# A change to a kernel

A Trainium2 kernel in raw Bass. Each change is traced through the code before it is run; then its result is given, and at the end why.

## The inputs

From the reference program:

~~~python
kernel_name = 'mk_macaron_d1_jaxref_r8_27e66d'
~~~

The reference program's inputs, by name, type and shape:

~~~text
L0_attn_x: float32 [8, 256, 256]
L0_attn_w_q: float32 [256, 256]
L0_attn_w_k: float32 [256, 256]
L0_attn_w_v: float32 [256, 256]
L0_attn_w_o: float32 [256, 256]
L0_attn_gate: float32 [1]
L0_attn_memories: float32 [4, 256, 256]
L0_attn_memory_norms: float32 [4, 256]
L0_ffn_w_gate: float32 [256, 64]
L0_ffn_w_shared_up: float32 [256, 128]
L0_ffn_w_shared_down: float32 [64, 256]
L0_ffn_w_up: float32 [64, 256, 64]
L0_ffn_w_down: float32 [64, 32, 256]
~~~

## The kernel

This version passes the check below. Parts that the changes do not touch are left out, as marked.

~~~python
from contextlib import ExitStack, contextmanager
import concourse.bass as bass
from concourse import mybir
F32 = mybir.dt.float32
BF16 = mybir.dt.bfloat16
U32 = mybir.dt.uint32
ALU = mybir.AluOpType
ACT = mybir.ActivationFunctionType
AX = mybir.AxisListType
P = 128
B, T, C = 8, 256, 256
N = B * T
NT = N // P
CC = C // P
E, H, HS = 64, 32, 64
TOPK, CAP = 6, 128
EG = 4
NG = E // EG
META = E + 1
ROW = C + META
SLOTS = E * CAP
# ... lines 22 to 27 stand in the diff
MEM = 4
QUAD = 32
# ... lines 30 to 34 left out
def need(eng, sem, count):
    if not (isinstance(count, int) and count <= 0):
        eng.wait_ge(sem, count)
class Own:
    def __init__(self, eng, sem):
        self.eng, self.sem, self.base, self.n = eng, sem, 0, 0
    def mark(self, ins):
        ins.then_inc(self.sem, 1)
        self.n += 1
    def settle(self):
        self.eng.wait_ge(self.sem, self.base + self.n)
    def link(self, ins):
        self.mark(ins)
        self.settle()
    @contextmanager
    def loop(self, start, end, per):
        total = self.base + self.n
        with self.eng.Fori(start, end) as i:
            self.base, self.n = i * per + (total - start * per), 0
            yield i
            assert self.n == per, (self.n, per)
        self.base, self.n = total + (end - start) * per, 0
def program(nc, x_in, w_tok, w_shared_down, w_up, w_down, w_q, w_k, w_v, w_o, memories, norms, gate, thirds, out, table, acc, layers=2, attention=True):
    ctx = ExitStack()
    with ctx:
        def sb(name, shape, dt=F32):
            return ctx.enter_context(nc.sbuf_tensor(name, shape, dt))
        def sem(name):
            return ctx.enter_context(nc.semaphore(name))
        bank = [ctx.enter_context(nc.psum_tensor(f"bank{i}", [P, 512], F32)) for i in range(8)]
        ident = sb("ident", [P, P])
        identb = sb("identb", [P, P], BF16)
        before = sb("before", [P, P], BF16)
        ones = sb("ones", [P, P], BF16)
        expert_no = sb("expert_no", [P, E])
        slot_end = sb("slot_end", [P, E])
        over_row = sb("over_row", [P, NT * TOPK])
        zrow = sb("zrow", [P, ROW])
        minus_half = sb("minus_half", [P, NT])
        wtok = sb("wtok", [P, CC, 2 * HS + E])
        wsd = sb("wsd", [HS, C])
        wup = sb("wup", [P, CC, E, 2 * H])
        wdn = sb("wdn", [P, NG, C])
        X = sb("X", [P, NT, C])
        st = sb("st", [P, NT, 6])
        mean = sb("mean", [P, NT])
        dev = sb("dev", [P, NT])
        ve = sb("ve", [P, NT])
        rstd = sb("rstd", [P, NT])
        rows = sb("rows", [P, NT, ROW])
        xT = sb("xT", [P, 2, CC * P])
        en = sb("en", [P, 2, E])
        tg = sb("tg", [P, 2, HS])
        sg = sb("sg", [P, 2, E + 2])
        sh1 = sb("sh1", [P, HS])
        sh = sb("sh", [P, 2, HS])
        shT = sb("shT", [HS, 2, P])
# ... lines 92 to 94 left out
        mask = sb("mask", [P, 2, E], BF16)
        chosen = sb("chosen", [P, E], BF16)
        end_of = sb("end_of", [P, 2, E])
        fits = sb("fits", [P, E])
# ... lines 99 to 104 stand in the diff
        meta = [sb(f"meta{u}", [P, EG, META]) for u in range(2)]
        xdT_both = sb("xdT", [P, 2, CC, EG * P])
# ... lines 107 to 110 left out
        ysb_both = sb("ysb", [P, 2, EG, C])
        ysb = [ysb_both[:, u] for u in range(2)]
        fin2, fin3 = ([m.rearrange("p (t c) -> p t c", c=C) for m in
# ... lines 114 to 119 stand in the diff
        gt = sb("gt", [P, 4])
        mean_w = sb("mean_w", [P, P])
# ... lines 122 to 124 left out
        qT = sb("qT", [P, CC * T])
        kT = sb("kT", [P, CC * T])
# ... lines 127 to 152 left out
        dve_own = sem("dve_own")
        var_ready, rstd_ready = sem("var_ready"), sem("rstd_ready")
        xn_ready, xT_psum, xT_ready, proj_ready, e_ready, tg_ready = (
            sem("xn_ready"), sem("xT_psum"), sem("xT_ready"), sem("proj_ready"), sem("e_ready"), sem("tg_ready"))
        sh_ready, mask_ready, weights_ready = sem("sh_ready"), sem("mask_ready"), sem("weights_ready")
        empty_set, table_set, ids_set = sem("empty_set"), sem("table_set"), sem("ids_set")
        chosen_ready, slot_psum, slot_ready, shT_psum, shT_ready = (
            sem("chosen_ready"), sem("slot_psum"), sem("slot_ready"), sem("shT_psum"), sem("shT_ready"))
        shd_psum, x_shared = sem("shd_psum"), sem("x_shared")
        row_ready, dispatched, meta_ready, idx_ready = sem("row_ready"), sem("dispatched"), sem("meta_ready"), sem("idx_ready")
# ... lines 163 to 168 left out
        acc_set = [sem(f"acc_set{r}") for r in range(EG)]
        acc_done = [sem(f"acc_done{r}") for r in range(EG)]
        fin_loaded = [sem(f"fin_loaded{c}") for c in range(4)]
        summed, stored = sem("summed"), sem("stored")
        aw_loaded, gate_exp, gate_ready = sem("aw_loaded"), sem("gate_exp"), sem("gate_ready")
        xn2_ready, xT2_psum, xT2_ready = sem("xn2_ready"), sem("xT2_psum"), sem("xT2_ready")
        q_psum, q_ready, k_psum, k_ready, v_psum, v_ready = (
            sem("q_psum"), sem("q_ready"), sem("k_psum"), sem("k_ready"), sem("v_psum"), sem("v_ready"))
        expq_ready, sigma_ready = sem("expq_ready"), sem("sigma_ready")
        pool_own = sem("pool_own")
        thirds_ready, thirds_stored = sem("thirds_ready"), sem("thirds_stored")
        stacked = [sem("stacked0"), sem("stacked1")]
        raw_psum, raw_ready, rel_psum, rel_ready, wm_ready = (
            sem("raw_psum"), sem("raw_ready"), sem("rel_psum"), sem("rel_ready"), sem("wm_ready"))
# ... lines 183 to 193 stand in the diff
        def _(sp):
            x_t = x_in.rearrange("(t p) c -> p t c", p=P)
# ... lines 196 to 198 left out
            acc_t = [a[0:N, :].rearrange("(t p) c -> p t c", p=P) for a in acc]
            sp.dma_start(X[:], x_t).then_inc(x_loaded, 16)
            sp.dma_start(wtok[:], w_tok).then_inc(tok_loaded, 16)
            sp.dma_start(wsd[:], w_shared_down).then_inc(tok_loaded, 16)
            sp.wait_ge(empty_set, 2)
            for c in range(8):
                sp.dma_start(slots_t[:, 8 * c:8 * c + 8, :], empty.to_broadcast([P, 8, ROW])).then_inc(table_set, 16)
            sp.dma_start(wup[:], w_up).then_inc(w_loaded, 16)
            sp.dma_start(wdn[:], w_down).then_inc(w_loaded, 16)
# ... lines 208 to 227 stand in the diff
                sp.wait_ge(dispatched, 16 * TOPK * NT * (f + 1))
                load_group(0, 0)
                load_group(0, 1)
                with sp.Fori(1, NG // 2) as i:
                    for u in range(2):
                        sp.wait_ge(t1_psum, 2 * i + (u - 1 + NG * f))
                        sp.wait_ge(meta_ready, 2 * i + (u - 1 + NG * f))
# ... lines 235 to 245 left out
            def stack(b, u):
                for w, (name, slots) in enumerate(((QS, Q_SLOTS), (KS, K_SLOTS))):
# ... lines 248 to 252 left out
                    for k in range(3):
                        sp.dma_start(thirds[u, w, k].rearrange("(c p) t -> p c t", p=P),
                                     part[w][:, k, :].rearrange("p (c t) -> p c t", c=CC)).then_inc(thirds_stored, 16)
                    sp.wait_ge(thirds_stored, (2 * b + w + 1) * 48)
                    if not u_first(b):
                        sp.wait_ge(s_psum, (b - 1) * UNITS)
                    for s_, k in enumerate(slots):
                        sp.dma_start(name[u][HD * s_:HD * s_ + HD, :, :],
                                     thirds[u, w, k].rearrange("(h d) t -> d h t", d=HD)).then_inc(stacked[u], 16)
# ... lines 262 to 274 stand in the diff
                    attention_()
            for c in range(4):
                sp.wait_ge(summed, 4 * (layers - 1) + c + 1)
                tiles = slice(4 * c, 4 * c + 4)
                sp.dma_start(out_t[:, tiles, :], X[:, tiles, :]).then_inc(stored, 16)
            sp.wait_ge(stored, 64)
        @block.gpsimd
        def _(pool):
            g = nc.gpsimd
            g.memset(zrow[:, 0:ROW - 1], 0.0).then_inc(empty_set, 1)
            g.iota(zrow[:, ROW - 1:ROW], [[0, 1]], base=N, channel_multiplier=1,
                   allow_small_or_imprecise_dtypes=True).then_inc(empty_set, 1)
# ... lines 287 to 296 left out
            for m, step, base in ((expert_no, 1, 0), (slot_end, CAP, CAP)):
                g.iota(m[:], [[step, E]], base=base, channel_multiplier=0,
                       allow_small_or_imprecise_dtypes=True).then_inc(const_set, 1)
            g.iota(over_row[:], [[P, NT * TOPK]], base=SLOTS + 1, channel_multiplier=1,
                   allow_small_or_imprecise_dtypes=True).then_inc(const_set, 1)
            pool.wait_ge(const_set, 10)
            g.affine_select(out=before[:], in_=before[:], compare_op=ALU.is_gt, fill=0.0, base=0,
                            pattern=[[1, P]], channel_multiplier=-1).then_inc(const_ready, 1)
            for m in (ident, identb):
                g.affine_select(out=m[:], in_=m[:], compare_op=ALU.not_equal, fill=1.0, base=0,
                                pattern=[[-1, P]], channel_multiplier=1).then_inc(const_ready, 1)
            pool.wait_ge(pool_own, 1)
            g.affine_select(out=causal[:], in_=causal[:], compare_op=ALU.is_ge, fill=-1e9, base=0,
                            pattern=[[0, 4], [-1, P]], channel_multiplier=1).then_inc(const_ready, 1)
            computed = [0]
            def reciprocal_deviations(t0, t1):
# ... lines 313 to 334 stand in the diff
                            pool.wait_ge(idx_ready, gi + NG * f + 1)
                            pool.wait_ge(ya_ready, gi + NG * f + 1)
                        if e == 2:
                            pool.wait_ge(yb_ready, gi + NG * f + 1)
                        if gi > 0:
                            pool.wait_ge(acc_done[e], gi * 16 + ADDS * f)
                        g.indirect_dma_start(out=acc[e][:, :],
                                             out_offset=bass.IndirectOffsetOnAxis(IDX[:, EG * gi + e:EG * gi + e + 1], 0),
                                             in_=ysb[gi % 2][:, e, :], in_offset=None, compute_op=ALU.add)\
                         .then_inc(acc_done[e], 16)
            def thirds_of(src, ready, w, b):
                pool.wait_ge(ready, b + 1)
                if not (isinstance(b, int) and b == 0):
                    pool.wait_ge(thirds_stored, b * 96 - 48 + 48 * w)
                base = 1 + 8 * b + 4 * w
                g.tensor_copy(part[w][:, 0, :], src[:]).then_inc(pool_own, 1)
                pool.wait_ge(pool_own, base + 1)
                g.tensor_tensor(rest[w][:], src[:], part[w][:, 0, :], ALU.subtract).then_inc(pool_own, 1)
                pool.wait_ge(pool_own, base + 2)
                g.tensor_copy(part[w][:, 1, :], rest[w][:]).then_inc(pool_own, 1)
                pool.wait_ge(pool_own, base + 3)
                g.tensor_tensor(rest[w][:], rest[w][:], part[w][:, 1, :], ALU.subtract).then_inc(pool_own, 1)
                pool.wait_ge(pool_own, base + 4)
# ... lines 358 to 368 stand in the diff
                    attention_()
        @block.scalar
        def _(act):
# ... lines 372 to 390 stand in the diff
                    if not last:
# ... lines 392 to 400 stand in the diff
                step(HALF - 1, 1, last=True)
                def copy_xd(i, u):
# ... lines 403 to 405 left out
                    a.activation(meta[u][:], xg[u][:, :, C:ROW], ACT.Copy).then_inc(meta_ready, 1)
                    act.wait_ge(t0_psum, 2 * i + u + NG * f + 1)
                    a.activation(xdT[u][:, 0, :], bank[0][:], ACT.Copy).then_inc(xd0_ready, 1)
# ... lines 409 to 464 left out
            def copy_xT2(b):
                act.wait_ge(xT2_psum, b + 1)
                a.activation(xT2[:].rearrange("p c t -> p (c t)"), bank[7][:], ACT.Copy).then_inc(xT2_ready, 1)
            def copy_v(b, u):
                act.wait_ge(v_psum, b + 1)
                a.activation(V[u][:, :, :, 0:HD], bank[6][:].rearrange("p (t h d) -> p t h d", t=2, h=NHEAD), ACT.Copy)\
                 .then_inc(v_ready, 1)
            def copy_o(b):
# ... lines 473 to 479 stand in the diff
                    if n == 2:
                        act.wait_ge(rel_ready, b + 1)
# ... lines 482 to 491 stand in the diff
                    if n == 4 and not last:
# ... lines 493 to 498 stand in the diff
                copy_xT2(0)
# ... lines 500 to 507 stand in the diff
                copy_o(B - 1)
                act.wait_ge(mixT_psum, B)
                a.activation(mixT[:].rearrange("p c t -> p (c t)"), bank[7][:], ACT.Copy).then_inc(mixT_ready, 1)
# ... lines 511 to 515 left out
        def _(dve):
            v = nc.vector
            own = Own(dve, dve_own)
# ... lines 519 to 525 stand in the diff
                own.link(v.tensor_tensor(ve[:, t], st[:, t, 2], st[:, t, 5], ALU.add))
                own.mark(v.tensor_scalar(mean[:, t], mean[:, t], 0.5, None, ALU.mult))
                own.mark(v.tensor_scalar(ve[:, t], ve[:, t], 1.0 / C, LN_EPS, ALU.mult, ALU.add))
                own.link(v.scalar_tensor_tensor(dev[:, t], dev[:, t], 0.25, dev[:, t], ALU.mult, ALU.mult))
                v.tensor_tensor(ve[:, t], ve[:, t], dev[:, t], ALU.add).then_inc(var_ready, 1)
# ... lines 531 to 538 left out
            dve.wait_ge(x_loaded, 16)
            with own.loop(0, NT, 1) as t:
# ... lines 541 to 557 stand in the diff
                    own.link(v.reciprocal(sg[:, u, 0:E], sg[:, u, 0:E]))
                    dve.wait_ge(tg_ready, s + 1)
                    own.mark(v.scalar_tensor_tensor(sh1[:], tg[:, u, :], 1.0, proj[:, HS:2 * HS], ALU.add, ALU.mult))
                    own.link(v.max(top8[:], sg[:, u, 0:E]))
                    v.tensor_tensor(sh[:, u, :], proj[:, 0:HS], sh1[:], ALU.mult).then_inc(sh_ready, 1)
                    own.mark(v.reduce_sum(ssum[:, 0:1], top8[:, 0:TOPK], AX.X))
                    own.link(v.memset(top8[:, TOPK:8], -1.0))
                    own.mark(v.reciprocal(ssum[:, 1:2], ssum[:, 0:1]))
                    own.link(v.match_replace(rep[:], top8[:], sg[:, u, :], -1.0))
                    v.tensor_tensor(mask[:, u, :], rep[:, 0:E], sg[:, u, 0:E], ALU.is_lt).then_inc(mask_ready, 1)
                    own.link(v.tensor_scalar(ssum[:, 2:3], ssum[:, 1:2], 0.25, None, ALU.mult))
                    dve.wait_ge(mask_ready, s + 1)
                    own.mark(v.tensor_tensor(end_of[:, u, :], slot_end[:], mask[:, u, :], ALU.mult))
                    v.scalar_tensor_tensor(rows[:, bass.ds(2 * i + u, 1), C:C + E].rearrange("p o c -> p (o c)"),
                                           sg[:, u, 0:E], ssum[:, 2:3], mask[:, u, :],
# ... lines 573 to 579 stand in the diff
                    own.link(v.scalar_tensor_tensor(key[:], at, 1.0, fits[:], ALU.add, ALU.mult))
                    v.tensor_tensor(chosen[:], chosen[:], mask[:, u, :], ALU.add).then_inc(chosen_ready, 1)
                    own.link(v.max(key8[:], key[:]))
                    own.link(v.scalar_tensor_tensor(over[:], key8[:, 0:TOPK], 0.0, over_row[:, bass.ds(TOPK * t, TOPK)],
                                                    ALU.is_equal, ALU.mult))
                    v.scalar_tensor_tensor(slot[:, bass.ds(t, 1), :].rearrange("p o k -> p (o k)"), key8[:, 0:TOPK], -1.0,
                                           over[:], ALU.add, ALU.add).then_inc(slot_ready, 1)
# ... lines 587 to 599 stand in the diff
                    add_shared(i, 0)
                    normalise(i + 1, 1)
# ... lines 602 to 716 left out
            def finalise(b):
# ... lines 718 to 723 left out
                for t in range(2):
                    w = rl[:, t, :].rearrange("p (h o) -> p h o", o=1).to_broadcast([P, NHEAD, HD])
                    own.mark(v.tensor_tensor(mix[:, t, :].rearrange("p (h d) -> p h d", h=NHEAD), o[t][:, :, 0:HD], w,
                                             ALU.mult))
# ... lines 728 to 733 stand in the diff
                v.tensor_tensor(x2, x2, bank[7][:].rearrange("p (t c) -> p t c", t=2), ALU.add).then_inc(wo_used, 1)
# ... lines 735 to 741 stand in the diff
                    if n or not first:
                        copy_pt(U - 1, (n - 1) % UNITS)
                    if n == 2 and not first:
                        finalise(b - 1)
                    if n == 0:
                        raws(b)
                        if not last:
                            normalise2(b + 1)
                    if n == 1:
                        rels(b)
                    if n == 3 and not last:
                        sigmas(b + 1, 1 - u)
                    if n == 4:
# ... lines 755 to 778 stand in the diff
                    attention_()
        @block.tensor
        def _(pe):
            m = nc.tensor
            pe.wait_ge(const_ready, 9)
# ... lines 784 to 790 stand in the diff
                    last.then_inc(xT_psum, 1)
                    pe.wait_ge(xT_ready, s + 1)
                    for c in range(CC):
                        last = m.matmul(bank[2 + u][:, 0:2 * HS + E], xT[:, u, P * c:P * c + P], wtok[:, c, :],
                                        start=(c == 0), stop=(c == CC - 1))
# ... lines 796 to 818 stand in the diff
                    project(i + 1, 1)
                    turn(i + 1, 0)
# ... lines 821 to 910 left out
            def turn_o(b):
                pe.wait_ge(OT_ready, 2 * b + 2)
                for t in range(2):
# ... lines 914 to 919 stand in the diff
                for c in range(CC):
                    for t in range(2):
# ... lines 922 to 978 left out
            def out_job(b):
                pe.wait_ge(mixT_ready, b + 1)
                for t in range(2):
                    for c in range(CC):
# ... lines 983 to 989 stand in the diff
                    if n == 0:
                        raw_job(b, u)
                    if n == 1:
                        rel_job(b)
                    if n or not first:
# ... lines 995 to 1002 stand in the diff
                        out_job(b - 1)
                    if 7 <= n < 11:
                        mem_job(b, u, n - 7, last)
                    if n >= 2:
                        values(b, u, n - 2)
                    elif not first:
                        values(b - 1, 1 - u, n + UNITS - 2)
            def attention_():
                pe.wait_ge(aw_loaded, 112)
                turn_x(0)
# ... lines 1013 to 1020 stand in the diff
                turn_p(UNITS * B - 1, UNITS - 1)
# ... lines 1022 to 1027 stand in the diff
                moe(f)
                if attention and f == 0:
                    attention_()
def kernel(L0_attn_x, L0_attn_w_q, L0_attn_w_k, L0_attn_w_v, L0_attn_w_o, L0_attn_gate, L0_attn_memories,
# ... lines 1032 to 1055 left out
    table = nc.dram_tensor("table", (TABLE, ROW), F32, kind="Internal").ap()
    acc = [nc.dram_tensor(f"acc{r}", (DUMP, C), F32, kind="Internal").ap() for r in range(EG)]
# ... lines 1058 to 1061 left out
~~~

## The check

Each version is built for the chip and then run in the instruction-level simulator with its race detector on. The run must end, and the outputs must be finite and agree with the reference within bounds. A version can fail by a data race, a semaphore race, a deadlock, NaN or inf, wrong values, a read of memory that it has not written, or a refusal by the build. The simulator fills memory that was never written with NaN and refuses most reads of bytes that still belong to an earlier tile.

## Change 1, to the kernel above

~~~diff
--- before.py
+++ after.py
@@ -22,6 +22,10 @@
 TABLE = SLOTS + TOPK * N
 DUMP = N + P
 HALF = NT // 2
+EARLY = NT - 4
+FIRST = (0, EARLY)
+SHIFT = NT - EARLY
+CHOSEN0 = (1, NT + 2 + EARLY // 2 - EARLY)
 LN_EPS = 1e-5
 NHEAD = 16
 HD = C // NHEAD
@@ -99,6 +103,14 @@
         key = sb("key", [P, E])
         key8 = sb("key8", [P, 8])
         over = sb("over", [P, TOPK])
+        sh1p = sb("sh1p", [P, 2, HS])
+        top8p = sb("top8p", [P, 2, 8])
+        repp = sb("repp", [P, 2, E + 2])
+        ssump = sb("ssump", [P, 3, 2])
+        fitsp = sb("fitsp", [P, 2, E])
+        keyp = sb("keyp", [P, 2, E])
+        key8p = sb("key8p", [P, 2, 8])
+        overp = sb("overp", [P, 2, TOPK])
         slot = sb("slot", [P, NT, TOPK], U32)
         IDX = sb("IDX", [P, E], U32)
         xg = [sb(f"xg{u}", [P, EG, ROW]) for u in range(2)]
@@ -114,6 +126,8 @@
                        (flat[:, 0:4 * C], flat[:, 4 * C:8 * C])] for flat in
                       (ysb_both[:].rearrange("p u e c -> p (u e c)"), xdT_both[:].rearrange("p u c s -> p (u c s)")))
         fin = rows[:].rearrange("p t c -> p (t c)")[:, 0:NT * C].rearrange("p (t c) -> p t c", c=C)
+        rowp = [xg[u][:, 0:2, :] for u in range(2)]
+        pj = xg[0][:, 2:4, 0:2 * HS + E]
         wq, wk, wv, wo = (sb(n, [P, CC, C]) for n in ("wq", "wk", "wv", "wo"))
         mems = sb("mems", [P, CC, MEM * C])
         nrm = sb("nrm", [P, CC, MEM])
@@ -183,11 +197,18 @@
         mem_psum, mem_used = sem("mem_psum"), sem("mem_used")
         s_psum, max_ready, p_ready, pt_psum, pt_ready, pv_done = (
             sem("s_psum"), sem("max_ready"), sem("p_ready"), sem("pt_psum"), sem("pt_ready"), sem("pv_done"))
+        pair_xn, pair_xT_psum, pair_xT, pair_proj_psum, pair_proj = (
+            sem("pair_xn"), sem("pair_xT_psum"), sem("pair_xT"), sem("pair_proj_psum"), sem("pair_proj"))
+        pair_sh, pair_mask, pair_weights, pair_ids = (
+            sem("pair_sh"), sem("pair_mask"), sem("pair_weights"), sem("pair_ids"))
+        pair_slot_psum, pair_slot_used, pair_slot, pair_shT, pair_shd_psum, pair_added = (
+            sem("pair_slot_psum"), sem("pair_slot_used"), sem("pair_slot"), sem("pair_shT"), sem("pair_shd_psum"),
+            sem("pair_added"))
         OT_ready, o_turned = sem("OT_ready"), sem("o_turned")
         mix_ready, mixT_psum, mixT_ready, wo_psum, wo_used = (
             sem("mix_ready"), sem("mixT_psum"), sem("mixT_ready"), sem("wo_psum"), sem("wo_used"))
         ZPARTS = NT // 4 + 1
-        INIT = [16 * NT] + [16 * ZPARTS] * (EG - 1)
+        SET0 = (16 * NT, 16 * (NT + EARLY // 2 + NT - EARLY))
         ADDS = 16 * NG
         block = ctx.enter_context(nc.Block())
         @block.sync
@@ -208,20 +229,19 @@
             for w, src in ((wq, w_q), (wk, w_k), (wv, w_v), (wo, w_o), (mems, memories), (nrm, norms)):
                 sp.dma_start(w[:], src).then_inc(aw_loaded, 16)
             sp.dma_start(gt[:, 0:1], gate.to_broadcast([P, 1])).then_inc(aw_loaded, 16)
-            def moe(f):
-                if f:
-                    sp.wait_ge(fin_loaded[3], 16 * EG)
-                    for c in range(3):
-                        sp.wait_ge(fin_loaded[c], 16 * EG)
+            def clear():
                 zeros = zrow[:, 0:C].rearrange("p (o c) -> p o c", o=1)
                 for r in range(1, EG):
                     for c in range(ZPARTS):
                         part_ = acc[r][4 * P * c:min(4 * P * (c + 1), DUMP), :].rearrange("(t p) c -> p t c", p=P)
                         sp.dma_start(part_, zeros.to_broadcast(list(part_.shape))).then_inc(acc_set[r], 16)
+            def moe(f):
+                if not f:
+                    clear()
                 if not f:
                     sp.dma_start(acc[0][N:DUMP, :], zrow[:, 0:C]).then_inc(w_loaded, 16)
-                with sp.Fori(0, NT) as t:
-                    sp.wait_ge(x_shared, t + NT * f + 1)
+                with sp.Fori(FIRST[f], NT) as t:
+                    sp.wait_ge(x_shared, t + SHIFT * f + 1)
                     sp.dma_start(acc_t[0][:, bass.ds(t, 1), :], X[:, bass.ds(t, 1), :]).then_inc(acc_set[0], 16)
                 def load_group(i, u):
                     sp.dma_start(xg[u][:], slots_t[:, bass.ds(EG * (2 * i + u), EG), :]).then_inc(slots_loaded[u], 16)
@@ -262,13 +282,21 @@
             def u_first(b):
                 return isinstance(b, int) and b < 2
             def attention_():
+                def store_pair(c):
+                    sp.wait_ge(pair_added, c + 1)
+                    sp.dma_start(acc_t[0][:, 2 * c:2 * c + 2, :], X[:, 2 * c:2 * c + 2, :]).then_inc(acc_set[0], 16)
                 sp.wait_ge(summed, 4)
                 for b in range(B):
                     stack(b, b % 2)
+                    if b == 2:
+                        clear()
+                    if b >= 3:
+                        store_pair(b - 3)
                     if b == 1:
                         for c in range(8):
                             sp.dma_start(slots_t[:, 8 * c:8 * c + 8, C:],
                                          empty[:, :, C:].to_broadcast([P, 8, META])).then_inc(table_set, 16)
+                store_pair(EARLY // 2 - 1)
             for f in range(layers):
                 moe(f)
                 if attention and f == 0:
@@ -313,22 +341,25 @@
                 computed[0] += 1
                 pool.wait_ge(var_ready, computed[0])
                 g.tensor_tensor(rstd[:, t0:t1], ve[:, t0:t1], minus_half[:, t0:t1], ALU.pow).then_inc(rstd_ready, 1)
+            def scatter(t, rows_):
+                for k in range(TOPK):
+                    g.indirect_dma_start(out=table[:, :], out_offset=bass.IndirectOffsetOnAxis(slot[:, t, k:k + 1], 0),
+                                         in_=rows_, in_offset=None).then_inc(dispatched, 16)
             def moe(f):
-                reciprocal_deviations(0, NT)
+                if not f:
+                    reciprocal_deviations(0, NT)
                 g.iota(rows[:, :, ROW - 1], [[P, NT]], base=0, channel_multiplier=1,
                        allow_small_or_imprecise_dtypes=True).then_inc(ids_set, 1)
                 pool.wait_ge(ids_set, f + 1)
                 pool.wait_ge(table_set, 128 * (f + 1))
-                for t in range(NT):
-                    pool.wait_ge(row_ready, t + 1 + NT * f)
-                    pool.wait_ge(weights_ready, t + 1 + NT * f)
-                    pool.wait_ge(slot_ready, t + 1 + NT * f)
-                    for k in range(TOPK):
-                        g.indirect_dma_start(out=table[:, :],
-                                             out_offset=bass.IndirectOffsetOnAxis(slot[:, t, k:k + 1], 0),
-                                             in_=rows[:, t, :], in_offset=None).then_inc(dispatched, 16)
+                for t in range(FIRST[f], NT):
+                    s = t + 1 + SHIFT * f
+                    pool.wait_ge(row_ready, s)
+                    pool.wait_ge(weights_ready, s)
+                    pool.wait_ge(slot_ready, s)
+                    scatter(t, rows[:, t, :])
                 for r in range(EG):
-                    pool.wait_ge(acc_set[r], INIT[r] * (f + 1))
+                    pool.wait_ge(acc_set[r], 16 * ZPARTS * (f + 1) if r else SET0[f])
                 for gi in range(NG):
                     for e in range(EG):
                         if e == 0:
@@ -358,11 +389,29 @@
                 g.tensor_copy(part[w][:, 2, :], rest[w][:]).then_inc(thirds_ready, 1)
             def attention_():
                 reciprocal_deviations(0, 4)
-                for b in range(B):
-                    thirds_of(qT, q_ready, 0, b)
-                    thirds_of(kT, k_ready, 1, b)
+                for b in range(B + 1):
+                    if b < B:
+                        thirds_of(qT, q_ready, 0, b)
+                        thirds_of(kT, k_ready, 1, b)
                     if b == 0:
                         reciprocal_deviations(4, NT)
+                    if b >= 2:
+                        reciprocal_deviations(2 * (b - 2), 2 * (b - 2) + 2)
+                    if b >= 3:
+                        dispatch_pair(b - 3)
+                reciprocal_deviations(NT - 2, NT)
+            def dispatch_pair(c):
+                if c >= 2:
+                    pool.wait_ge(dispatched, 16 * TOPK * (NT + 2 * (c - 1)))
+                g.iota(rowp[c % 2][:, :, ROW - 1], [[P, 2]], base=2 * P * c, channel_multiplier=1,
+                       allow_small_or_imprecise_dtypes=True).then_inc(pair_ids, 1)
+                pool.wait_ge(pair_ids, c + 1)
+                pool.wait_ge(pair_xn, 2 * c + 2)
+                pool.wait_ge(pair_weights, 2 * c + 2)
+                pool.wait_ge(pair_slot, c + 1)
+                pool.wait_ge(table_set, 256)
+                for t in range(2):
+                    scatter(2 * c + t, rowp[c % 2][:, t, :])
             for f in range(layers):
                 moe(f)
                 if attention and f == 0:
@@ -372,19 +421,19 @@
             a = nc.scalar
             def moe(f):
                 def copy_xT(i, u):
-                    s = 2 * i + u + NT * f
+                    s = 2 * i + u + SHIFT * f
                     act.wait_ge(xn_ready, s + 1)
                     a.activation(rows[:, bass.ds(2 * i + u, 1), 0:C].rearrange("p o c -> p (o c)"), xn[:, u, :], ACT.Copy)\
                      .then_inc(row_ready, 1)
                     act.wait_ge(xT_psum, s + 1)
                     a.activation(xT[:, u, :], bank[u][:, 0:CC * P], ACT.Copy).then_inc(xT_ready, 1)
                 def exp_gates(i, u):
-                    s = 2 * i + u + NT * f
+                    s = 2 * i + u + SHIFT * f
                     act.wait_ge(proj_ready, s + 1)
                     a.activation(en[:, u, :], bank[2 + u][:, 2 * HS:2 * HS + E], ACT.Exp, scale=-1.0).then_inc(e_ready, 1)
                     a.activation(tg[:, u, :], bank[2 + u][:, HS:2 * HS], ACT.Tanh, scale=0.5).then_inc(tg_ready, 1)
                 def copy_shT(i, u):
-                    s = 2 * i + u + NT * f
+                    s = 2 * i + u + SHIFT * f
                     act.wait_ge(shT_psum, s + 1)
                     a.activation(shT[:, u, :], bank[5][0:HS, 0:P], ACT.Copy).then_inc(shT_ready, 1)
                 def step(i, u, last=False):
@@ -392,9 +441,10 @@
                         copy_xT(i + u, 1 - u)
                         exp_gates(i + u, 1 - u)
                     copy_shT(i, u)
-                copy_xT(0, 0)
-                exp_gates(0, 0)
-                with act.Fori(0, HALF - 1) as i:
+                i0 = FIRST[f] // 2
+                copy_xT(i0, 0)
+                exp_gates(i0, 0)
+                with act.Fori(i0, HALF - 1) as i:
                     step(i, 0)
                     step(i, 1)
                 step(HALF - 1, 0)
@@ -473,7 +523,7 @@
                 act.wait_ge(pv_done, UNITS * b + UNITS)
                 for t in range(2):
                     a.activation(OT[:, t, :], bank[4 + t][:], ACT.Copy).then_inc(OT_ready, 1)
-            def body(b, u, first=False, last=False):
+            def body(b, u, first=False, last=False, pair=True):
                 for n in range(UNITS):
                     if n == 2 and not first:
                         copy_o(b - 1)
@@ -482,10 +532,19 @@
                         a.activation(wm[:, 0:MEM], rel[:], ACT.Exp, bias=wsc[:, 0:1], accum_out=wsc[:, 1:2])\
                          .then_inc(wm_ready, 1)
                     exps(b, u, n)
+                    if n == 0 and pair:
+                        act.wait_ge(pair_xT_psum, b - 1)
+                        a.activation(xT[:].rearrange("p t c -> p (t c)"), bank[7][:], ACT.Copy).then_inc(pair_xT, 1)
                     if n == 1 and not last:
                         copy_xT2(b + 1)
                     if n == 2 and not last:
                         copy_qT(b + 1, 1 - u)
+                    if n == 2 and pair:
+                        act.wait_ge(pair_proj_psum, b - 1)
+                        both = bank[7][:, 0:2 * (2 * HS + E)].rearrange("p (t c) -> p t c", t=2)
+                        a.activation(en[:], both[:, :, 2 * HS:], ACT.Exp, scale=-1.0).then_inc(pair_proj, 1)
+                        a.activation(tg[:], both[:, :, HS:2 * HS], ACT.Tanh, scale=0.5).then_inc(pair_proj, 1)
+                        a.activation(pj[:], both, ACT.Copy).then_inc(pair_proj, 1)
                     if n == 3 and not first:
                         act.wait_ge(mixT_psum, b)
                         a.activation(mixT[:].rearrange("p c t -> p (c t)"), bank[7][:], ACT.Copy).then_inc(mixT_ready, 1)
@@ -493,6 +552,10 @@
                         copy_kT(b + 1)
                     if n == 6 and not last:
                         copy_v(b + 1, 1 - u)
+                    if n == 6 and pair:
+                        act.wait_ge(pair_slot_psum, b - 1)
+                        a.activation(shT[:], bank[7][0:HS, P:3 * P].rearrange("p (t c) -> p t c", t=2), ACT.Copy)\
+                         .then_inc(pair_shT, 1)
             def attention_():
                 act.wait_ge(aw_loaded, 112)
                 a.activation(gt[:, 1:2], gt[:, 0:1], ACT.Exp, scale=-1.0).then_inc(gate_exp, 1)
@@ -500,8 +563,10 @@
                 copy_qT(0, 0)
                 copy_kT(0)
                 copy_v(0, 0)
-                body(0, 0, first=True)
-                with act.Fori(0, B // 2 - 1) as i:
+                body(0, 0, first=True, pair=False)
+                body(1, 1, pair=False)
+                body(2, 0)
+                with act.Fori(1, B // 2 - 1) as i:
                     body(2 * i + 1, 1)
                     body(2 * i + 2, 0)
                 body(B - 1, 1, last=True)
@@ -519,7 +584,7 @@
             def stats(t):
                 own.mark(v.bn_stats(st[:, t, :], X[:, t, :]))
             def variance(t0=0, t1=NT):
-                t = slice(t0, t1)
+                t = slice(t0, t1) if isinstance(t0, int) else bass.ds(t0, 2)
                 own.settle()
                 own.mark(v.tensor_tensor(mean[:, t], st[:, t, 1], st[:, t, 4], ALU.add))
                 own.mark(v.tensor_tensor(dev[:, t], st[:, t, 1], st[:, t, 4], ALU.subtract))
@@ -541,17 +606,18 @@
                 stats(t)
             variance()
             def moe(f):
-                dve.wait_ge(rstd_ready, 3 * f + 1)
-                v.tensor_copy(chosen[:], expert_no[:]).then_inc(chosen_ready, 1)
+                dve.wait_ge(rstd_ready, (2 + B) * f + 1)
+                if not f:
+                    v.tensor_copy(chosen[:], expert_no[:]).then_inc(chosen_ready, 1)
                 def normalise(i, u):
                     t = 2 * i + u
                     if f or not (isinstance(i, int) and i == 0):
-                        dve.wait_ge(xT_psum, t + NT * f - 1)
-                        dve.wait_ge(row_ready, t + NT * f - 1)
+                        dve.wait_ge(xT_psum, t + SHIFT * f - 1)
+                        dve.wait_ge(row_ready, t + SHIFT * f - 1)
                     v.tensor_scalar(xn[:, u, :], X[:, bass.ds(t, 1), :].rearrange("p o c -> p (o c)"), mean[:, bass.ds(t, 1)],
                                     rstd[:, bass.ds(t, 1)], ALU.subtract, ALU.mult).then_inc(xn_ready, 1)
                 def route(i, u):
-                    s = 2 * i + u + NT * f
+                    s = 2 * i + u + SHIFT * f
                     proj = bank[2 + u]
                     dve.wait_ge(e_ready, s + 1)
                     own.link(v.tensor_scalar_add(sg[:, u, 0:E], en[:, u, :], 1.0))
@@ -573,7 +639,7 @@
                                            ALU.mult, ALU.mult).then_inc(weights_ready, 1)
                 def place(i, u):
                     t = 2 * i + u
-                    s = t + NT * f
+                    s = t + SHIFT * f
                     at = bank[4][:, 0:E]
                     dve.wait_ge(slot_psum, s + 1)
                     own.link(v.tensor_tensor(fits[:], at, end_of[:, u, :], ALU.is_lt))
@@ -587,13 +653,14 @@
                 def add_shared(i, u):
                     t = 2 * i + u
                     x = X[:, bass.ds(t, 1), :].rearrange("p o c -> p (o c)")
-                    dve.wait_ge(shd_psum, t + NT * f + 1)
+                    dve.wait_ge(shd_psum, t + SHIFT * f + 1)
                     v.scalar_tensor_tensor(x, bank[6 + u][:, 0:C], 0.25, x, ALU.mult, ALU.add)\
                      .then_inc(x_shared, 1)
-                normalise(0, 0)
-                normalise(0, 1)
-                route(0, 0)
-                with own.loop(0, HALF - 1, 28) as i:
+                i0 = FIRST[f] // 2
+                normalise(i0, 0)
+                normalise(i0, 1)
+                route(i0, 0)
+                with own.loop(i0, HALF - 1, 28) as i:
                     normalise(i + 1, 0)
                     route(i, 1)
                     place(i, 0)
@@ -728,6 +795,53 @@
                 own.settle()
                 dve.wait_ge(mem_used, 4 * b + 4)
                 v.tensor_tensor(mix[:], mix[:], memo[:], ALU.add).then_inc(mix_ready, 1)
+            def pair_normalise(c, u):
+                dve.wait_ge(rstd_ready, c + 4)
+                need(dve, dispatched, c * (16 * TOPK * 2) + 16 * TOPK * (NT - 2))
+                for t in range(2):
+                    v.tensor_scalar(rowp[u][:, t, 0:C], X[:, bass.ds(2 * c + t, 1), :].rearrange("p o c -> p (o c)"),
+                                    mean[:, bass.ds(2 * c + t, 1)], rstd[:, bass.ds(2 * c + t, 1)],
+                                    ALU.subtract, ALU.mult).then_inc(pair_xn, 1)
+            def pair_route(c, u):
+                dve.wait_ge(pair_proj, 3 * c + 3)
+                own.link(v.tensor_scalar_add(sg[:, :, 0:E], en[:], 1.0))
+                own.link(v.reciprocal(sg[:, :, 0:E], sg[:, :, 0:E]))
+                own.mark(v.scalar_tensor_tensor(sh1p[:], tg[:], 1.0, pj[:, :, HS:2 * HS], ALU.add, ALU.mult))
+                own.mark(v.max(top8p[:, 0, :], sg[:, 0, 0:E]))
+                own.link(v.max(top8p[:, 1, :], sg[:, 1, 0:E]))
+                v.tensor_tensor(sh[:], pj[:, :, 0:HS], sh1p[:], ALU.mult).then_inc(pair_sh, 1)
+                own.mark(v.reduce_sum(ssump[:, 0, :], top8p[:, :, 0:TOPK], AX.X))
+                own.link(v.memset(top8p[:, :, TOPK:8], -1.0))
+                own.mark(v.reciprocal(ssump[:, 1, :], ssump[:, 0, :]))
+                own.mark(v.match_replace(repp[:, 0, :], top8p[:, 0, :], sg[:, 0, :], -1.0))
+                own.link(v.match_replace(repp[:, 1, :], top8p[:, 1, :], sg[:, 1, :], -1.0))
+                v.tensor_tensor(mask[:], repp[:, :, 0:E], sg[:, :, 0:E], ALU.is_lt).then_inc(pair_mask, 1)
+                own.link(v.tensor_scalar(ssump[:, 2, :], ssump[:, 1, :], 0.25, None, ALU.mult))
+                dve.wait_ge(pair_mask, c + 1)
+                own.mark(v.tensor_tensor(end_of[:], slot_end[:].rearrange("p (o e) -> p o e", o=1).to_broadcast([P, 2, E]),
+                                         mask[:], ALU.mult))
+                for t in range(2):
+                    v.scalar_tensor_tensor(rowp[u][:, t, C:C + E], sg[:, t, 0:E], ssump[:, 2, t:t + 1], mask[:, t, :],
+                                           ALU.mult, ALU.mult).then_inc(pair_weights, 1)
+            def pair_place(c):
+                at = bank[7][:, 0:2 * E].rearrange("p (t e) -> p t e", t=2)
+                dve.wait_ge(pair_slot_psum, c + 1)
+                own.link(v.tensor_tensor(fitsp[:], at, end_of[:], ALU.is_lt))
+                v.scalar_tensor_tensor(keyp[:], at, 1.0, fitsp[:], ALU.add, ALU.mult).then_inc(pair_slot_used, 1)
+                own.link(v.tensor_tensor(chosen[:], chosen[:], mask[:, 0, :], ALU.add))
+                dve.wait_ge(pair_slot_used, c + 1)
+                v.tensor_tensor(chosen[:], chosen[:], mask[:, 1, :], ALU.add).then_inc(chosen_ready, 1)
+                own.mark(v.max(key8p[:, 0, :], keyp[:, 0, :]))
+                own.link(v.max(key8p[:, 1, :], keyp[:, 1, :]))
+                at_row = over_row[:, bass.ds(2 * TOPK * c, 2 * TOPK)].rearrange("p (t k) -> p t k", t=2)
+                own.link(v.scalar_tensor_tensor(overp[:], key8p[:, :, 0:TOPK], 0.0, at_row, ALU.is_equal, ALU.mult))
+                v.scalar_tensor_tensor(slot[:, bass.ds(2 * c, 2), :], key8p[:, :, 0:TOPK], -1.0, overp[:],
+                                       ALU.add, ALU.add).then_inc(pair_slot, 1)
+            def pair_add(c):
+                x2 = X[:, bass.ds(2 * c, 2), :]
+                dve.wait_ge(pair_shd_psum, c + 1)
+                v.scalar_tensor_tensor(x2, bank[7][:].rearrange("p (t c) -> p t c", t=2), 0.25, x2, ALU.mult, ALU.add)\
+                 .then_inc(pair_added, 1)
             def residual(b):
                 dve.wait_ge(wo_psum, b + 1)
                 x2 = X[:, bass.ds(2 * b, 2), :]
@@ -735,7 +849,8 @@
                 dve.wait_ge(wo_used, b + 1)
                 stats(2 * b)
                 stats(2 * b + 1)
-            def body(b, u, first=False, last=False):
+                variance(2 * b, 2 * b + 2)
+            def body(b, u, first=False, last=False, pair=True):
                 for n in range(UNITS):
                     U = UNITS * b + n
                     rowmax(b, n)
@@ -755,24 +870,34 @@
                         coefs(b)
                     if n == 5 and not first:
                         residual(b - 1)
+                    if pair and n == 0:
+                        pair_normalise(b - 2, u)
+                    if pair and n == 3:
+                        pair_route(b - 2, u)
+                    if pair and n == 7:
+                        pair_place(b - 2)
                     if 7 <= n < 11:
                         mem_sum(b, n - 7)
+                    if pair and n == 11:
+                        pair_add(b - 2)
             def attention_():
                 dve.wait_ge(gate_exp, 1)
                 own.link(v.tensor_scalar_add(gt[:, 1:2], gt[:, 1:2], 1.0))
                 own.link(v.reciprocal(gt[:, 2:3], gt[:, 1:2]))
                 own.link(v.tensor_scalar(gt[:, 3:4], gt[:, 2:3], -1.0, 1.0, ALU.mult, ALU.add))
+                v.tensor_copy(chosen[:], expert_no[:]).then_inc(chosen_ready, 1)
                 sigmas(0, 0)
                 dve.wait_ge(rstd_ready, 3)
-                body(0, 0, first=True)
-                with own.loop(0, B // 2 - 1, 2 * 19) as i:
+                body(0, 0, first=True, pair=False)
+                body(1, 1, pair=False)
+                body(2, 0)
+                with own.loop(1, B // 2 - 1, 2 * 42) as i:
                     body(2 * i + 1, 1)
                     body(2 * i + 2, 0)
                 body(B - 1, 1, last=True)
                 copy_pt(UNITS * B - 1, UNITS - 1)
                 finalise(B - 1)
                 residual(B - 1)
-                variance()
             for f in range(layers):
                 moe(f)
                 if attention and f == 0:
@@ -784,7 +909,7 @@
             pe.wait_ge(tok_loaded, 32)
             def moe(f):
                 def project(i, u):
-                    s = 2 * i + u + NT * f
+                    s = 2 * i + u + SHIFT * f
                     pe.wait_ge(xn_ready, s + 1)
                     for c in range(CC):
                         last = m.transpose(bank[u][:, P * c:P * c + P], xn[:, u, P * c:P * c + P], ident[:])
@@ -796,23 +921,24 @@
                     last.then_inc(proj_ready, 1)
                 def turn(i, u):
                     t = 2 * i + u
-                    s = t + NT * f
+                    s = t + SHIFT * f
                     pe.wait_ge(sh_ready, s + 1)
                     pe.wait_ge(mask_ready, s + 1)
-                    pe.wait_ge(chosen_ready, t + ((NT + 1) * f + 1))
+                    pe.wait_ge(chosen_ready, t + CHOSEN0[f])
                     m.matmul(bank[4][:, 0:E], ones[:], chosen[:], start=True, stop=False)
                     m.matmul(bank[4][:, 0:E], before[:], mask[:, u, :], start=False, stop=True)\
                      .then_inc(slot_psum, 1)
                     m.transpose(bank[5][0:HS, 0:P], sh[:, u, :], ident[:]).then_inc(shT_psum, 1)
                 def shared_down(i, u):
-                    s = 2 * i + u + NT * f
+                    s = 2 * i + u + SHIFT * f
                     pe.wait_ge(shT_ready, s + 1)
                     m.matmul(bank[6 + u][:, 0:C], shT[:, u, :], wsd[:], start=True, stop=True).then_inc(shd_psum, 1)
-                project(0, 0)
-                project(0, 1)
-                turn(0, 0)
-                shared_down(0, 0)
-                with pe.Fori(0, HALF - 1) as i:
+                i0 = FIRST[f] // 2
+                project(i0, 0)
+                project(i0, 1)
+                turn(i0, 0)
+                shared_down(i0, 0)
+                with pe.Fori(i0, HALF - 1) as i:
                     project(i + 1, 0)
                     turn(i, 1)
                     shared_down(i, 1)
@@ -914,6 +1040,41 @@
                     for j in range(4):
                         last = m.transpose(bank[4 + t][:, P * j:P * j + P], OT[:, t, P * j:P * j + P], ident[:])
                 last.then_inc(o_turned, 1)
+            def pair_turn(c, u):
+                pe.wait_ge(pair_xn, 2 * c + 2)
+                pe.wait_ge(mem_used, 4 * c + 8)
+                need(pe, pair_added, c)
+                for t in range(2):
+                    for j in range(CC):
+                        last = m.transpose(bank[7][:, C * t + P * j:C * t + P * j + P], rowp[u][:, t, P * j:P * j + P],
+                                           ident[:])
+                last.then_inc(pair_xT_psum, 1)
+            def pair_project(c):
+                pe.wait_ge(pair_xT, c + 1)
+                for t in range(2):
+                    cols = slice((2 * HS + E) * t, (2 * HS + E) * (t + 1))
+                    for j in range(CC):
+                        last = m.matmul(bank[7][:, cols], xT[:, t, P * j:P * j + P], wtok[:, j, :],
+                                        start=(j == 0), stop=(j == CC - 1))
+                last.then_inc(pair_proj_psum, 1)
+            def pair_places(c, b):
+                pe.wait_ge(wo_used, b)
+                pe.wait_ge(pair_sh, c + 1)
+                pe.wait_ge(pair_mask, c + 1)
+                pe.wait_ge(chosen_ready, c + NT + 2)
+                m.matmul(bank[7][:, 0:E], ones[:], chosen[:], start=True, stop=False)
+                m.matmul(bank[7][:, 0:E], before[:], mask[:, 0, :], start=False, stop=True)
+                m.matmul(bank[7][:, E:2 * E], ones[:], chosen[:], start=True, stop=False)
+                m.matmul(bank[7][:, E:2 * E], ones[:], mask[:, 0, :], start=False, stop=False)
+                m.matmul(bank[7][:, E:2 * E], before[:], mask[:, 1, :], start=False, stop=True)
+                for t in range(2):
+                    last = m.transpose(bank[7][0:HS, P * (t + 1):P * (t + 2)], sh[:, t, :], ident[:])
+                last.then_inc(pair_slot_psum, 1)
+            def pair_shared_down(c, b):
+                pe.wait_ge(mem_used, 4 * b + 3)
+                for t in range(2):
+                    last = m.matmul(bank[7][:, C * t:C * t + C], shT[:, t, :], wsd[:], start=True, stop=True)
+                last.then_inc(pair_shd_psum, 1)
             def turn_x(b):
                 pe.wait_ge(xn2_ready, 2 * b + 2)
                 need(pe, mem_used, 4 * b - 4)
@@ -983,7 +1144,7 @@
                         last = m.matmul(bank[7][:, C * t:C * t + C], mixT[:, c, P * t:P * t + P], wo[:, c, :],
                                         start=(c == 0), stop=(c == CC - 1))
                 last.then_inc(wo_psum, 1)
-            def body(b, u, first=False, last=False):
+            def body(b, u, first=False, last=False, pair=True):
                 for n in range(UNITS):
                     U = UNITS * b + n
                     scores(b, u, n)
@@ -995,8 +1156,23 @@
                         turn_p(U - 1, (n - 1) % UNITS)
                     if n == 2 and not first:
                         turn_o(b - 1)
+                    if pair and n == 0:
+                        pair_turn(b - 2, u)
+                    if pair and n == 1:
+                        pe.wait_ge(pair_xT, b - 1)
                     if not last:
                         {1: turn_x, 2: q_job, 4: k_job, 6: v_job}.get(n, lambda b: None)(b + 1)
+                    if pair and n == 2:
+                        pair_project(b - 2)
+                    if pair and n == 3:
+                        pe.wait_ge(pair_proj, 3 * b - 3)
+                    if pair and n == 6:
+                        pair_places(b - 2, b)
+                    if pair and n == 7:
+                        pe.wait_ge(pair_slot_used, b - 1)
+                        pe.wait_ge(pair_shT, b - 1)
+                    if pair and n == 11:
+                        pair_shared_down(b - 2, b)
                     if n == 3 and not first:
                         mix_job(b - 1, last)
                     if n == 5 and not first:
@@ -1013,8 +1189,10 @@
                 q_job(0)
                 k_job(0)
                 v_job(0)
-                body(0, 0, first=True)
-                with pe.Fori(0, B // 2 - 1) as i:
+                body(0, 0, first=True, pair=False)
+                body(1, 1, pair=False)
+                body(2, 0)
+                with pe.Fori(1, B // 2 - 1) as i:
                     body(2 * i + 1, 1)
                     body(2 * i + 2, 0)
                 body(B - 1, 1, last=True)
@@ -1022,6 +1200,7 @@
                 values(B - 1, 1, UNITS - 2)
                 values(B - 1, 1, UNITS - 1)
                 turn_o(B - 1)
+                pe.wait_ge(pair_added, EARLY // 2)
                 mix_job(B - 1, True)
                 out_job(B - 1)
             for f in range(layers):
~~~

### Trace

1. Hunks in order.
- Constants: NT=16, EARLY=12, FIRST=(0,12), SHIFT=4, CHOSEN0=(1,12).
- New SBUF: sh1p, top8p, repp, ssump, fitsp, keyp, key8p, overp. New views: rowp[u]=xg[u][:,0:2,:] and pj=xg[0][:,2:4,0:193].
- New semaphores pair_*; INIT becomes SET0=(256,416).
- SP: `clear()` moves to b==2 of attention for layer 1; `store_pair`; the layer-1 X stores start at tile 12.
- Pool: `scatter`, shorter layer-1 dispatch, per-pair rstd, `dispatch_pair` on `dispatched`.
- ACT: SHIFT offsets, pair copies out of bank 7 at n=0, 2, 6.
- DVE: per-pair variance, pair_normalise, pair_route, pair_place, pair_add; loop count 84.
- PE: pair_turn, pair_project, pair_places, pair_shared_down, all in bank 7; body(1) and body(2) peeled.

2. Do the layer-1 counters line up? Tile 12 gives s=12+4=16, and layer 0 left each per-tile semaphore at 16. chosen_ready: 1+16 in layer 0, one copy in attention (18), six pairs (24). `t + CHOSEN0[1]` at t=12 is 24. `pair_places` waits c+18, so c=0 sees the fresh copy. These agree.

3. rstd_ready and var_ready: the initial variance makes 1, and the two attention calls on Pool are counts 2 and 3. The eight residuals then give var counts 4 to 11. Pool at b=2 issues rstd count 4, which `pair_normalise(0)` awaits as c+4. Iterations 2 to 8 add seven, the last call one, giving 11; `(2 + B) * f + 1` is 11. This matches.

4. Does the DVE loop assertion hold? The old body counted 19. Variance adds 6, pair_route 12 (add, reciprocal, sh1p, two max, reduce, memset, reciprocal, two match_replace, scale, end_of), pair_place 5 (fits, chosen, two max, over). 19+23=42, so `2 * 42` holds.

5. Are pair_route's own reads settled? ssump row 0 is settled by the link on the memset, row 1 by the link on the second match_replace, row 2 by its own link. end_of is only marked, but `variance` begins with `own.settle()` in residual at n=5, before pair_place at n=7. Shapes are [P,2,64], [P,2,6] and [P,2,66], consistent. The variance ends with dev linked, so mean is finished before rstd is released.

6. Can the engines deadlock? In body(2), PE pair_turn(0) needs pair_xn 2, which needs rstd 4 from Pool b=2, which needs residual(0) in body(1). Pool issues `dispatch_pair(0)` at b=3 after thirds(3), and that waits for pair_slot 1 from body(2) n=7. Body(3) needs thirds(3), issued earlier. SP `store_pair(0)` follows stack(3) and needs pair_added 1 from body(2) n=11. The last trip, c=5 in body(7), is met by Pool b=8 and the final store. At n=7 PE waits for pair_slot_used after turn_p, so DVE's copy_pt is already supplied. No cycle appears.

7. DRAM sums: acc_set[0] in layer 1 is 16*(16+6+4)=416=SET0[1]. The other acc_set reach 80*2. `clear` at b==2 follows `sp.wait_ge(summed, 4)`, after the layer-0 sums consumed acc. `dispatched` at the end is 1536+6*192+4*96=3072=16*6*16*2. The xg reload waits for that whole total, so rowp and pj are released then.

8. Bank 7: pair_xT is waited for before turn_x, pair_proj before mix_job, `wo_used` b before pair_places, pair_slot_used and pair_shT before mem_job. The banks of q_job, k_job and mem_job are left out, so overlap with those cannot be settled. Zero regions: each group in pair_places is opened and finished before the next start, so cleared bits do no harm.

9. Do ACT and DVE meet in bank 7? After pair_slot_psum, ACT reads `bank[7][0:HS, P:3 * P]` at n=6 and DVE reads `bank[7][:, 0:2 * E]` at n=7. Both wait only on pair_slot_psum. The Trainium skill's PSUM page says that two engines reading one bank and quadrant at once collide, even on disjoint columns. DVE first runs rowmax(7) and copy_pt, and exps(6) precedes ACT's copy, so no printed line orders the two reads. In time DVE tends to come later, after scores(7). This is a possible bank conflict, dependent on timing or on how read pairs are judged.

10. Is rowp reuse ordered against the scatters? `pair_normalise(c, u)` waits `dispatched` for c*192+1344. For c=0 and c=1 this is at most 1536, the whole of layer 0, reached long before. For c=2 it is 1728=1536+192, meant as "pair 0 has left rowp[0]". Which increments can be outstanding by then?

11. Pool b=4 runs thirds(4), the rstd call, then `dispatch_pair(1)`. The only guard on dispatched is `if c >= 2`, so pair 1's twelve DMAs are issued with no wait on pair 0's twelve. All 24 add 16 to the same `dispatched`. When DVE in body(4) waits for 1728, 192 may come from a mix of both pairs. The DMA page states that a DMA's increment is spread over engines that finish independently, and that two DMAs in flight sharing one semaphore can fill each other's count.

12. Does another line close it? Pool's own `dispatch_pair(2)` waits 16*6*(16+2)=1728 too, again with pair 1 already issued, and then overwrites rowp[0]'s id column. c=3 asks 1920 with pair 2 in flight. The `table_set` wait concerns other DMAs. Pool issue order is not completion order, so nothing closes it. The older code keeps split semaphores for such slots: `stacked[u]`, `slots_loaded[u]`, `acc_done[e]`, `fin_loaded[c]`; or it waits for the whole amount issued.

13. Weighing: counters, shapes, aliases of xg and loop totals hold. Two weak points remain. The waits on `dispatched` at partial totals can be met by different increments on any schedule in which pair 1 is issued first, which is the usual one. The bank-7 read pair comes earlier in the run but depends on overlap. The forecast is a semaphore race on `dispatched`, with a bank conflict as second choice.

Verdict before the run: it fails with a semaphore race (chance of passing: 30 in 100).

### Result

The version failed with a data race.

~~~text
PsumBankConflict: PSUM bank conflict (core 0): DVE READ(bank7) and the earlier Activation READ(bank7) both use PSUM bank 7, partitions 0-31, and nothing orders them: the earlier instruction is Activation instruction #279 and engine DVE is only synchronized with Activation instructions through #277.
Prior Instruction I-2434 : ACT Activation wait:S[pair_slot_psum]>=1 out=[dt.float32@shT_set:[[256, 64], [1, 256]]] in=[dt.float32@bank7_set+128:[[512, 64], [1, 256]], 0, 1, 0] func=ActivationFunctionType.Copy  update:S[pair_shT]++1
Current Instruction I-3915 : DVE TensorTensor wait:S[pair_slot_psum]>=1 out=[dt.float32@fitsp_set:[[128, 128], [1, 128]]] in=[dt.float32@bank7_set:[[512, 128], [1, 128]], dt.float32@end_of_set:[[128, 128], [1, 128]]] op=AluOpType.is_lt  update:S[dve_own]++1
~~~

## Trying a fix

Step 9 found it: Activation #279, the `pair_shT` copy, and DVE's `fitsp` read share bank 7, while DVE is synchronized only through #277. `pair_place` must await `pair_shT`. Separately, steps 10 to 12 hold: `dispatched` needs each pair's issue held behind all earlier increments.

~~~diff
--- before.py
+++ after.py
@@ -402,6 +402,6 @@
                 reciprocal_deviations(NT - 2, NT)
             def dispatch_pair(c):
-                if c >= 2:
-                    pool.wait_ge(dispatched, 16 * TOPK * (NT + 2 * (c - 1)))
+                if c >= 1:
+                    pool.wait_ge(dispatched, 16 * TOPK * (NT + 2 * c))
                 g.iota(rowp[c % 2][:, :, ROW - 1], [[P, 2]], base=2 * P * c, channel_multiplier=1,
                        allow_small_or_imprecise_dtypes=True).then_inc(pair_ids, 1)
@@ -798,5 +798,6 @@
             def pair_normalise(c, u):
                 dve.wait_ge(rstd_ready, c + 4)
-                need(dve, dispatched, c * (16 * TOPK * 2) + 16 * TOPK * (NT - 2))
+                if not (isinstance(c, int) and c == 0):
+                    dve.wait_ge(dispatched, c * (16 * TOPK * 2) + 16 * TOPK * (NT - 2))
                 for t in range(2):
                     v.tensor_scalar(rowp[u][:, t, 0:C], X[:, bass.ds(2 * c + t, 1), :].rearrange("p o c -> p (o c)"),
@@ -827,4 +828,5 @@
                 at = bank[7][:, 0:2 * E].rearrange("p (t e) -> p t e", t=2)
                 dve.wait_ge(pair_slot_psum, c + 1)
+                dve.wait_ge(pair_shT, c + 1)
                 own.link(v.tensor_tensor(fitsp[:], at, end_of[:], ALU.is_lt))
                 v.scalar_tensor_tensor(keyp[:], at, 1.0, fitsp[:], ALU.add, ALU.mult).then_inc(pair_slot_used, 1)
~~~

ACT copies at n=6 after a row maximum DVE has already given, so the new wait at n=7 closes no cycle. Pool holds pair c until 96 * (16 + 2c) has arrived, so DVE's lower totals cannot be filled by a later pair; c=0 needs no such wait. The own-counts stay at 42. The risk left is an overlap in left-out bank users or another hidden race, which weighs less than the two closed faults. Chance of passing: 77 in 100.

The patched version passed the check.

The pass confirms the `pair_shT` wait, a cure for the bank conflict; nothing was run on a chip. The `dispatched` hunks were not tested alone, so their need is not proven. They give up any overlap of one pair's scatters with the next pair's. "needs each pair's issue held" is too strong: a semaphore per slot, as in `slots_loaded[u]`, would also serve.

## Why change 1 failed

The rule is on the Trainium skill's PSUM page: two engines on one bank and quadrant at once collide, reads against reads and disjoint columns included. In the per-tile code the matching reads use separate banks: `copy_shT` reads bank 5 and `place` reads bank 4, so they need no order between them. A chip would be harmed whenever the two reads overlap, with an error and mostly wrong data; whether they overlap in time was not measured.

The trace in hindsight. Step 9 found the exact pair and the missing order, then called it "dependent on timing or on how read pairs are judged". That was the wrong turn. The race detector asks for an order and not for an overlap, and the cited PSUM page already counts reads against reads. Step 13 then put the bank conflict second, although it notes that this pair comes earlier: body(2) precedes the c=2 wait in body(4). Step 1 also ends `pj` at column 193; `0:2 * HS + E` ends at 192, a slip that decides nothing here.

Steps 10 to 12 rest on a real ambiguity in the printed waits. Among DMA increments of 16 each, as on `dispatched`, one that a wait does not count is safe only when it is ordered after the wait or after the increments counted, and pair 1's were ordered after neither. No run shows whether the check would report it, since the failing version stopped at the bank conflict. In the patched version Pool waits for 1728 before it issues pair 1, so DVE's wait for 1728 at c=2 can only be met by layer 0 and pair 0.

To carry over. When two engines access the same PSUM bank and quadrant, reads included, look for a wait or a chain of waits that orders the two accesses. A PE increment that releases both does not order them, disjoint columns do not excuse the missing order, and likely timing does not supply it.
